# A change to a kernel

A Trainium2 kernel in raw Bass. Each change is traced through the code before it is run; then its result is given, and at the end why.

## The inputs

From the reference program:

~~~python
kernel_name = 'mk_xattn_seq_d4_seqx_r4_b56f73'
~~~

The reference program's inputs, by name, type and shape:

~~~text
x: float32 [4, 512, 512]
ctx_2048: float32 [4, 1601, 512]
mask_BxS2_bf1: bool [4, 1601]
mask_Bx1xSxS2_ff0: float32 [4, 1, 512, 1601]
mask_BxS2_ik0: int32 [4, 1601]
L0_xattn_ln1_w: float32 [512]
L0_xattn_ln1_b: float32 [512]
L0_xattn_ln2_w: float32 [512]
L0_xattn_ln2_b: float32 [512]
L0_xattn_maa_x: float32 [512]
L0_xattn_maa_w1: float32 [512, 160]
L0_xattn_maa_w2: float32 [5, 32, 512]
L0_xattn_maa_stack: float32 [5, 512]
L0_xattn_time_decay: float32 [512]
L0_xattn_decay_w1: float32 [512, 64]
L0_xattn_decay_w2: float32 [64, 512]
L0_xattn_faaaa: float32 [32, 16]
L0_xattn_Wr: float32 [512, 512]
L0_xattn_Wk: float32 [512, 512]
L0_xattn_Wv: float32 [512, 512]
L0_xattn_Wg: float32 [512, 512]
L0_xattn_Wo: float32 [512, 512]
L0_xattn_gn_w: float32 [512]
L0_xattn_gn_b: float32 [512]
L0_xattn_ffn_maa_k: float32 [512]
L0_xattn_ffn_maa_r: float32 [512]
L0_xattn_ffn_Wk: float32 [512, 512]
L0_xattn_ffn_Wr: float32 [512, 512]
L0_xattn_ffn_Wv: float32 [512, 512]
L1_xattn_Wq: float32 [512, 512]
L1_xattn_Wk: float32 [512, 512]
L1_xattn_Wv: float32 [512, 512]
L1_xattn_Wo: float32 [512, 512]
L1_xattn_ln_gamma: float32 [512]
L1_xattn_ln_beta: float32 [512]
L1_xattn_gate: float32 [1]
L2_xattn_Wq: float32 [512, 512]
L2_xattn_bq: float32 [512]
L2_xattn_Wk: float32 [512, 128]
L2_xattn_bk: float32 [128]
L2_xattn_Wv: float32 [512, 128]
L2_xattn_bv: float32 [128]
L2_xattn_Wo: float32 [512, 512]
L2_xattn_bo: float32 [512]
L2_xattn_gamma: float32 [512]
L2_xattn_beta: float32 [512]
L3_xattn_q_w: float32 [512, 512]
L3_xattn_q_b: float32 [512]
L3_xattn_kv_w: float32 [512, 1024]
L3_xattn_kv_b: float32 [1024]
L3_xattn_out_w: float32 [512, 512]
L3_xattn_out_b: float32 [512]
L3_xattn_postnorm_w: float32 [512]
L3_xattn_mlp_w1: float32 [512, 2048]
L3_xattn_mlp_b1: float32 [2048]
L3_xattn_mlp_w2: float32 [2048, 512]
L3_xattn_mlp_b2: float32 [512]
~~~

## The kernel

This version passes the check below. Parts that the changes do not touch are left out, as marked.

~~~python
from contextlib import ExitStack
import concourse.bass as bass
from concourse import mybir
F32, F16 = mybir.dt.float32, mybir.dt.float16
U8, I32 = mybir.dt.uint8, mybir.dt.int32
ALU, ACT, AX = mybir.AluOpType, mybir.ActivationFunctionType, mybir.AxisListType
P = 128
B, T, E = 4, 512, 512
C = E // P
S2 = 1601
KT = 512
FULL, TAIL = S2 // KT, S2 % KT
HS = 16
MASKED = 32768.0
QUAD = 4
class Phase:
    def __init__(self, nc, ctx, tag):
        self.nc, self.ctx, self.tag, self.sems = nc, ctx, tag, []
    def sb(self, name, shape, dt=F32):
        return self.ctx.enter_context(self.nc.sbuf_tensor(f"{self.tag}_{name}", shape, dt))
    def ps(self, name, shape, dt=F32):
        return self.ctx.enter_context(self.nc.psum_tensor(f"{self.tag}_{name}", shape, dt))
    def sem(self, name):
        s = self.ctx.enter_context(self.nc.semaphore(f"{self.tag}_{name}"))
        self.sems.append(s)
        return s
    def renew(self):
        numbers = sorted(s.num for s in self.sems)
        if numbers[-1] - numbers[0] + 1 == len(numbers):
            self.nc.sync.sem_clear(range(numbers[0], numbers[-1] + 1))
        else:
            for s in self.sems:
                self.nc.sync.sem_clear(s)
        self.nc.all_engine_barrier()
class Chain:
    def __init__(self, eng, sem):
        self.eng, self.sem, self.n = eng, sem, 0
# ... lines 38 to 71 left out
    ph = Phase(nc, ctx, "const")
    k = {}
    k["mean"] = ph.sb("mean", [P, P])
    k["ones"] = ph.sb("ones", [P, P])
    k["eps5"] = ph.sb("eps5", [P, 1])
    k["eps6"] = ph.sb("eps6", [P, 1])
    k["ident"] = ph.sb("ident", [P, P])
# ... lines 79 to 82 left out
    loaded, made, step, stored = ph.sem("loaded"), ph.sem("made"), ph.sem("step"), ph.sem("stored")
    with ExitStack() as short:
        rows = Phase(nc, short, "masks")
# ... lines 86 to 90 left out
        block = short.enter_context(nc.Block())
# ... lines 92 to 122 left out
        ph = Phase(nc, ctx, "mix")
# ... lines 124 to 140 left out
        loaded, product, drained, step = ph.sem("loaded"), ph.sem("product"), ph.sem("drained"), ph.sem("step")
        normed, squared, shifted, mixedup, ready = (ph.sem(n) for n in ("normed", "squared", "shifted", "mixedup", "ready"))
        centred, decays = ph.sem("centred"), ph.sem("decays")
        stored = [ph.sem(f"stored{i}") for i in range(2)]
# ... lines 145 to 149 left out
            def _(sp):
                load_weights(sp, loaded, [(W[n][:], chunked(w[n + "0"])) for n in W] + [
                    (w1[:], chunked(w["maa_w1"])), (w2[:], w["maa_w2"][0:P, :]), (w2g[:], w["maa_w2"][P:P + 32, :]),
                    (dw1[:], chunked(w["decay_w1"])), (dw2[:], w["decay_w2"]), (lnw[:], column(w["ln1_w"])),
                    (lnb[:], column(w["ln1_b"])), (mx[:], column(w["maa_x"])), (td[:], column(w["time_decay"])),
                    (stack[:], w["maa_stack"])])
# ... lines 156 to 169 left out
                def _(sp):
                    sp.dma_start(x[:], w["x_t"][b].rearrange("(c p) t -> p c t", p=P)).then_inc(loaded, 16)
                    sp.dma_start(prev[:], w["prev1"][b]).then_inc(loaded, 16)
                    for n, i in enumerate(ORDER):
                        sp.wait_ge(drained, first["own", i] + (1 + C if i == 1 else C))
                        if i == 1:
                            sp.wait_ge(decays, 1)
                        sp.dma_start(w[DEST[i]][b].rearrange("c p t -> p c t"), y[n % 2][:]).then_inc(stored[n % 2], 16)
                    sp.wait_ge(stored[0], 16 * 3)
                    sp.wait_ge(stored[1], 16 * 2)
# ... lines 180 to 189 left out
                    def mix(i):
                        for c in range(C):
                            f = slice(c * P, (c + 1) * P)
                            if i < 4:
                                r = slice(32 * i, 32 * i + 32)
                                group([(w2[r, f], th[r, :])])
                            else:
                                group([(w2g[:, f], thg[:])])
# ... lines 198 to 221 left out
                    def mix(n, i):
                        dst = (sq, u)[n % 2]
                        if n >= 2:
                            act.wait_ge(mixedup, n - 1)
                        for c in range(C):
                            drain(dst[:, c, :], ACT.Identity, bias=stack[:, i, c:c + 1])
# ... lines 228 to 273 left out
        ph = Phase(nc, ctx, "scan")
# ... lines 275 to 284 left out
        acc = ph.ps("acc", [P, 2, T])
        pb = ph.ps("pb", [P, T])
        loaded = [ph.sem(f"loaded{i}") for i in range(2)]
        first, spread, mul, scanned, zdone, reduced, rukdone, bonused, outdone, step, seeded = (
            ph.sem(n) for n in ("first", "spread", "mul", "scanned", "zdone", "reduced", "rukdone", "bonused", "outdone", "step", "seeded"))
        stored = [ph.sem(f"stored{i}") for i in range(2)]
        with nc.Block() as block:
            @block.sync
            def _(sp):
                load_weights(sp, first, [(bonus[:], column(w["faaaa"]))])
        ph.renew()
        LAG = 2
# ... lines 297 to 340 left out
                def _(act):
                    act.wait_ge(first, 16)
                    for n in range(C * HS):
                        if n >= 3:
                            act.wait_ge(zdone, n - 2)
                            act.wait_ge(scanned, n - 2)
                        nc.scalar.activation(S[n % 3][:, 0:1], s0[:, n // HS, n % HS:n % HS + 1],
                                             ACT.Identity).then_inc(seeded, 1)
                @block.gpsimd
                def _(pool):
                    for n in range(C * HS):
                        pool.wait_ge(scanned, n + 1)
                        if n >= 3:
                            pool.wait_ge(reduced, n - 2)
                        nc.gpsimd.tensor_tensor(Z[n % 3][:], src["r"][n // HS % 2][:], S[n % 3][:, 0:T],
                                                ALU.mult).then_inc(zdone, 1)
# ... lines 357 to 392 left out
def norm_drains(nc, act, drain, mean, centred_x, squares, std, eps, centred, squared, n=T):
# ... lines 394 to 407 left out
def split_store(sp, sem, w, name, b, rows, hi, lo, cols=slice(0, T)):
    n = cols.stop - cols.start if isinstance(cols, slice) else T
    for part, half in (("hi", hi), ("lo", lo)):
# ... lines 411 to 414 left out
        ph = Phase(nc, ctx, "ffn")
# ... lines 416 to 418 left out
        att, gate, x, gmean, gstd, sq, o = (big(n) for n in ("att", "gate", "x", "gmean", "gstd", "sq", "o"))
# ... lines 420 to 424 left out
        loaded, product, drained, step = ph.sem("loaded"), ph.sem("product"), ph.sem("drained"), ph.sem("step")
        gcentred, gsquared, gated, residual, centred, squared, normed, mixed, relu2, done, halves, stored = (
            ph.sem(n) for n in ("gcentred", "gsquared", "gated", "residual", "centred", "squared", "normed", "mixed",
                                "relu2", "done", "halves", "stored"))
        with nc.Block() as block:
            @block.sync
            def _(sp):
                load_weights(sp, loaded, [(W[n][:], chunked(w[n])) for n in W] + [(vec[n][:], w[n]) for n in vec])
# ... lines 433 to 529 left out
        self.hi, self.lo = hi, lo
# ... lines 531 to 541 left out
            def _(sp):
                load_weights(sp, loaded, [(stage, src) for stage, (_, src) in zip(stages, round_)])
            @block.vector
            def _(dve):
                dve.wait_ge(loaded, 16 * len(round_))
                for i, (stage, (dst, _)) in enumerate(zip(stages, round_)):
                    nc.vector.tensor_scalar(dst.hi, stage, WSCALE, None, ALU.mult).then_inc(high, 1)
                    dve.wait_ge(high, i + 1)
                    nc.vector.scalar_tensor_tensor(dst.lo, stage, WSCALE, dst.hi, ALU.mult, ALU.subtract).then_inc(done, 1)
                dve.wait_ge(done, len(round_))
# ... lines 552 to 554 left out
        ph = Phase(nc, ctx, "ctx")
# ... lines 556 to 567 left out
        hi, lo = ([ph.sb(f"{n}{i}", [P, C, KT], F16) for i in range(2)] for n in ("hi", "lo"))
# ... lines 569 to 572 left out
        loaded, product, drained, step = ph.sem("loaded"), ph.sem("product"), ph.sem("drained"), ph.sem("step")
        centred, squared, normed, halves = (ph.sem(n) for n in ("centred", "squared", "normed", "halves"))
        ph.splitting = ph.sem("high"), ph.sem("low")
        xsplit, asplit = ph.sem("xsplit"), ph.sem("asplit")
        arrived = [ph.sem(f"arrived{i}") for i in range(2)]
        stored = {n: ph.sem(f"stored_{n}") for n in ("k1", "k2", "k3")}
# ... lines 579 to 582 left out
            def _(sp):
                load_weights(sp, loaded, [(vec[n][:], w[n]) for n in vec] + [(row[n][:], w[n].unsqueeze(0)) for n in row])
            @block.vector
            def _(dve):
                nc.vector.memset(scaled_one[:], WSCALE).then_inc(step, 1)
# ... lines 588 to 754 left out
def attention(nc, w, k, layer, add=False):
    dh = 16 if layer == 2 else 32
    latents = T if layer == 3 else 0
    NK = latents + S2
    NT = -(-NK // P)
    quads = E // dh // QUAD
    KH = 1 if layer == 2 else QUAD
    HALF = [("hi", "hi"), ("hi", "lo"), ("lo", "hi")] + ([("lo", "lo")] if dh == 16 else [])
    STACK = len(HALF) * dh
    WITH_ONES = layer == 2
    BANKS = 1 if WITH_ONES else 2
    RING1, RING2 = (4, 3) if WITH_ONES else (3, 3)
    MROW = P - 1
    PIECES = -(-NK // T)
    PIECE = -(-NK // PIECES)
    UNITS = QUAD * C * PIECES
    PER = -(-(UNITS + 1) // (NT - 2))
    END1 = UNITS // PER
    NB = 3
    OUTS = QUAD if dh < 32 else 1
    NP = 2 if WITH_ONES else 3
    PH = QUAD - 1
    PADDS, DADDS = PH * (NT - 1), NT - 1
    with ExitStack() as ctx:
        ph = Phase(nc, ctx, f"att{layer}{'m' if add else ''}")
        VC = 32 if WITH_ONES else P
        Q = [ph.sb(f"q{i}", [P, QUAD, T], F16) for i in range(NB)]
        K = [ph.sb(f"k{i}", [P, KH, NK], F16) for i in range(NB)]
        V = [ph.sb(f"v{i}", [P, NT, VC]) for i in range(NB)]
        prob = [ph.sb(f"prob{i}", [P, QUAD, T]) for i in range(NP)]
        acc = [ph.sb(f"acc{i}", [P, QUAD, T]) for i in range(0 if WITH_ONES else 2)]
        part = ph.sb("part", [P, QUAD * C, PIECES])
        top = ph.sb("top", [P, QUAD * C])
        topT = ph.sb("topT", [QUAD * C, P], F32 if add else F16)
        sums_sb = ph.sb("sums_sb", [P, T])
        recip, spread, out = ph.sb("recip", [P, T]), ph.sb("spread", [P, T]), ph.sb("out", [P, T])
        scores1 = ph.ps("scores1", [P, RING1, T])
        scores2 = ph.ps("scores2", [P, RING2, T])
        sums = ph.ps("sums", [P, BANKS, T])
        if add:
# ... lines 795 to 797 left out
            summed = ph.sb("summed", [P, RING2, T])
            maxima = [ph.sb(f"maxima{i}", [P, QUAD, T]) for i in range(NB)]
        added, padded, dadded, denom = (ph.sem(n) for n in ("added", "padded", "dadded", "denom"))
        fixed, loaded = ph.sem("fixed"), [ph.sem(f"loaded{i}") for i in range(NB)]
        scored, reduced, maxed, turned, rounded, topout, topsent, cleared = (
            ph.sem(n) for n in ("scored", "reduced", "maxed", "turned", "rounded", "topout", "topsent", "cleared"))
        shifted, masked, exped, mixdone, evacuated, normed, stored, step = (
            ph.sem(n) for n in ("shifted", "masked", "exped", "mixdone", "evacuated", "normed", "stored", "step"))
        def once(b):
            with nc.Block() as block:
                @block.vector
                def _(dve):
                    for i in range(NB):
                        nc.vector.memset(Q[i][:], 0.0).then_inc(cleared, 1)
                        nc.vector.memset(K[i][:], 0.0).then_inc(cleared, 1)
                @block.sync
                def _(sp):
# ... lines 815 to 821 left out
                    if add:
                        full = NT - 1
# ... lines 824 to 828 left out
        LOADS = 2 * len(HALF) + 2 + (0 if layer == 2 else 1) + (4 if latents else 0)
        def load(sp, j, i):
            def go(dst, src):
                sp.dma_start(dst, src).then_inc(loaded[i], 16)
            rows = bass.ds(j * (QUAD * dh), QUAD * dh)
# ... lines 834 to 840 left out
            lt, full = latents // P, S2 // P
# ... lines 842 to 846 left out
            if layer != 2:
                km = w[f"km{layer}"].rearrange("b g s -> (b g) s")[j]
                go(K[i][STACK:STACK + 1, :, latents:], km.unsqueeze(0).unsqueeze(0).broadcast_to([1, KH, S2]))
        def run(j, steps, left=None):
# ... lines 851 to 857 left out
            with nc.Block() as block:
                @block.sync
                def _(sp):
# ... lines 861 to 863 left out
                    for s, (p2, p1, ld) in enumerate(plan):
# ... lines 865 to 868 left out
                        if s:
                            sp.wait_ge(normed, s)
                            rows = w[f"o{layer}"][bass.ds(plan[s - 1][0][0] * (QUAD * dh), QUAD * dh)]
# ... lines 872 to 883 left out
                    if steps:
                        sp.wait_ge(normed, steps)
                        rows = w[f"o{layer}"][bass.ds(plan[-1][0][0] * (QUAD * dh), QUAD * dh)]
# ... lines 887 to 896 left out
                def _(pe):
                    seen1 = 0
                    for s, (p2, p1, _) in enumerate(plan):
                        def pass1():
# ... lines 901 to 903 left out
                            for u in range(UNITS + 1):
# ... lines 905 to 911 left out
                                else:
                                    h, c, piece = u // (C * PIECES), u // PIECES % C, u % PIECES
                                    k0, k1 = piece * PIECE, min(NK, (piece + 1) * PIECE)
# ... lines 915 to 918 left out
                        one = pass1() if p1 else iter(())
                        if p2:
# ... lines 921 to 924 left out
                            def shift(kt, h):
                                n = (s * NT + kt) * QUAD + h
                                kw = min(P, NK - kt * P)
                                if n >= RING2:
                                    pe.wait_ge(masked if add else exped, n - RING2 + 1)
                                nc.tensor.matmul(scores2[0:kw, n % RING2, :],
                                                 K[i][0:used, 0 if KH == 1 else h, kt * P:kt * P + kw],
                                                 Q[i][0:used, h, :], start=True, stop=True).then_inc(shifted, 1)
                            def mix(t):
                                kw = min(P, NK - t * P)
# ... lines 935 to 938 left out
                                for h in range(QUAD):
                                    v0 = 0 if KH == 1 else 32 * h
                                    ins = nc.tensor.matmul(sums[32 * h:32 * h + 32, 0, :], V[i][0:kw, t, v0:v0 + 32],
                                                           pr[0:kw, h, :], start=t == 0, stop=t == NT - 1,
                                                           tile_position=(0, 32 * h))
                                ins.then_inc(mixdone, 1)
                            def denominators(of):
# ... lines 946 to 949 left out
                                for h in range(QUAD):
                                    ins = nc.tensor.matmul(sums[32 * h:32 * h + 32, 1, :], k["ones"][:, 0:32],
                                                           acc[of % 2][:, h, :], start=True, stop=True,
                                                           tile_position=(0, 32 * h))
# ... lines 954 to 975 left out
                def _(act):
                    for s, (p2, p1, _) in enumerate(plan):
# ... lines 978 to 983 left out
                        for kt in range(NT if p2 else 0):
# ... lines 985 to 991 left out
                            kw = min(P, NK - kt * P)
# ... lines 993 to 1002 left out
                def _(pool):
                    for g in range(0 if BANKS == 1 else steps * NT):
                        s, kt = g // NT, g % NT
                        if kt == 0:
                            continue
                        kw = min(P, NK - kt * P)
                        if kt == 1 and s >= 2:
                            pool.wait_ge(denom, s - 1)
                        for h in range(PH):
# ... lines 1012 to 1015 left out
                            so_far = prob[(g - 1) % NP] if kt == 1 else acc[s % 2]
# ... lines 1017 to 1019 left out
                def _(dve):
                    link = Chain(dve, step)
                    def normalise(s):
# ... lines 1023 to 1035 left out
                    def add_up(s, kt):
                        g, kw, h = s * NT + kt, min(P, NK - kt * P), QUAD - 1
# ... lines 1038 to 1042 left out
                        so_far = prob[(g - 1) % NP] if kt == 1 else acc[s % 2]
# ... lines 1044 to 1046 left out
                    for s, (p2, p1, _) in enumerate(plan):
                        def pass1():
                            for u in range(UNITS):
                                h, c, piece = u // (C * PIECES), u // PIECES % C, u % PIECES
                                n = s * (UNITS + 1) + u
                                k0, k1 = piece * PIECE, min(NK, (piece + 1) * PIECE)
                                dve.wait_ge(scored, s * UNITS + u + 1)
                                dst, src = part[:, h * C + c, piece:piece + 1], scores1[:, n % RING1, 0:k1 - k0]
                                if add:
                                    if n >= RING1:
                                        dve.wait_ge(reduced, n - RING1 + 1)
                                    nc.vector.tensor_tensor_reduce(
                                        out=junk[:, n % RING1, 0:k1 - k0], in0=src, in1=mask[:, c, k0:k1], scale=1.0,
                                        scalar=-3.0e38, op0=ALU.add, op1=ALU.max, accum_out=dst).then_inc(reduced, 1)
                                else:
                                    nc.vector.reduce_max(dst, src, AX.X).then_inc(reduced, 1)
# ... lines 1063 to 1067 left out
                            dve.wait_ge(reduced, s * (UNITS + 1) + UNITS)
                            nc.vector.reduce_max(top[:], part[:], AX.X).then_inc(maxed, 1)
                            yield
                            dve.wait_ge(rounded, s + 1)
                            dve.wait_ge(maxed, s + 1)
                            nc.vector.memset(part[:], 0.0).then_inc(reduced, 1)
                            yield
                        one = pass1() if p1 else iter(())
                        if p2 and add:
                            units = UNITS + 1 if p1 else 0
                            if s:
                                dve.wait_ge(topsent, 16 * s)
                            for kt in range(NT):
                                kw = min(P, NK - kt * P)
                                budget = min(PER, units)
                                units -= budget
                                for h in range(QUAD):
                                    n = (s * NT + kt) * QUAD + h
                                    dve.wait_ge(shifted, n + 1)
                                    if n >= RING2:
                                        dve.wait_ge(exped, n - RING2 + 1)
                                    nc.vector.tensor_tensor(summed[0:kw, n % RING2, :], scores2[0:kw, n % RING2, :],
                                                            mask_t[0:kw, kt, :], ALU.add).then_inc(added, 1)
                                    dve.wait_ge(added, n + 1)
                                    nc.vector.tensor_tensor(summed[0:kw, n % RING2, :], summed[0:kw, n % RING2, :],
                                                            maxima[p2[1]][0:kw, h, :], ALU.subtract).then_inc(masked, 1)
# ... lines 1094 to 1096 left out
                                for _ in range(budget):
                                    next(one, None)
                        for _ in one:
                            pass
                        for _ in pending:
                            pass
                        if p2:
                            if BANKS == 2:
                                for kt in range(max(1, (UNITS - 1 - 2) // PER if p1 else 1), NT):
                                    add_up(s, kt)
                            dve.wait_ge(mixdone, NT * (s + 1))
                            if s:
                                dve.wait_ge(normed, s)
                            nc.vector.tensor_copy(sums_sb[:], sums[:, 0, :]).then_inc(evacuated, 1)
                            dve.wait_ge(evacuated, s + 1)
                            pending = normalise(s)
                    for _ in pending:
                        pass
            ph.renew()
        def whole(first, count):
            turn = NB * (1 if add else 2)
            bodies = (count - 2) // turn
            run(first, 0)
            with nc.Fori(0, bodies) as i:
                run(first + i * turn, turn)
            rest = count - bodies * turn
            run(first + bodies * turn, rest, rest)
        if add:
            with nc.Fori(0, B) as b:
                once(b)
                whole(b * quads, quads)
# ... lines 1128 to 1133 stand in the diff
        m = [ph.sb(f"m{i}", [P, C, S2]) for i in range(2)]
        ends = ph.sb("ends", [P, 2 * B])
        odd, count = ph.sb("odd", [P, 2 * B]), ph.sb("count", [P, 2 * B])
        seen, flag = ph.sb("seen", [P, 1]), ph.sb("flag", [P, 1], I32)
        psum = ph.ps("psum", [P, T])
        loaded = [ph.sem(f"loaded{i}") for i in range(2)]
        reduced, marked, summed, made, step, stored = (
            ph.sem(n) for n in ("reduced", "marked", "summed", "made", "step", "stored"))
        with nc.Block() as block:
            @block.sync
            def _(sp):
                for b in range(B):
                    if b >= 2:
                        sp.wait_ge(reduced, 2 * (b - 1))
                    sp.dma_start(m[b % 2][:], w["mask2"][b].rearrange("(c p) s -> p c s", p=P)).then_inc(loaded[b % 2], 16)
                sp.wait_ge(made, 1)
                sp.dma_start(w["anymask"], flag[0:1, :]).then_inc(stored, 16)
                sp.wait_ge(stored, 16)
            @block.tensor
            def _(pe):
                pe.wait_ge(marked, 1)
                nc.tensor.matmul(psum[:, 0:2 * B], k["ones"][:], odd[:], start=True, stop=True).then_inc(summed, 1)
            @block.vector
            def _(dve):
                link = Chain(dve, step)
                for b in range(B):
                    dve.wait_ge(loaded[b % 2], 16 * (b // 2 + 1))
                    flat = m[b % 2][:].rearrange("p c s -> p (c s)")
                    nc.vector.reduce_max(ends[:, 2 * b:2 * b + 1], flat, AX.X).then_inc(reduced, 1)
                    nc.vector.tensor_reduce(ends[:, 2 * b + 1:2 * b + 2], flat, AX.X, ALU.min).then_inc(reduced, 1)
                dve.wait_ge(reduced, 2 * B)
                nc.vector.tensor_scalar(odd[:], ends[:], 0.0, None, ALU.not_equal).then_inc(marked, 1)
                dve.wait_ge(summed, 1)
# ... lines 1167 to 1172 left out
def attention2(nc, w, k):
    some = masks_at_all(nc, w, k)
    with nc.If(some == 0):
        attention(nc, w, k, 2)
    with nc.Else():
        attention(nc, w, k, 2, add=True)
def scratch(nc, w):
    def dram(name, shape, dt=F32):
        w[name] = nc.dram_tensor(name, shape, dt).ap()
    for n in "rkvwg":
        dram("s_" + n, [B, C, P, T])
    dram("s_att", [B, C, P, T])
    for n in ("km1", "km3"):
        dram(n, [B, QUAD, S2], F16)
    for n in ("x1", "x2", "x3"):
        dram(n, [B, E, T])
    for n in ("o1", "o2", "o3"):
        dram(n, [B * E, T])
    for j in (1, 2, 3):
        for part in ("hi", "lo"):
            dram(f"q{j}{part}", [B * E, T], F16)
    for j, rows in ((1, E), (2, P), (3, E)):
        for part in ("hi", "lo"):
            dram(f"k{j}{part}", [B * rows, S2], F16)
    for part in ("hi", "lo"):
        dram(f"kx{part}", [B * E, T], F16)
    dram("v1", [B * QUAD, S2, P])
    dram("v2", [B * 8, S2, HS])
    dram("v3", [B * QUAD, S2, P])
    dram("vx", [B * QUAD, T, P])
# ... lines 1203 to 1208 stand in the diff
        W = {n: ph.sb(n, [P, C, E]) for n in ("Wo1", "Wq2")}
        bq, gate = ph.sb("bq", [P, C]), ph.sb("gate", [P, 1])
        o, x, y, q = (ph.sb(n, [P, C, T]) for n in ("o", "x", "y", "q"))
        qhi, qlo = ph.sb("qhi", [P, C, T], F16), ph.sb("qlo", [P, C, T], F16)
        psum = ph.ps("psum", [P, 8, T])
        loaded, product, drained, step = ph.sem("loaded"), ph.sem("product"), ph.sem("drained"), ph.sem("step")
        done, halves, stored = ph.sem("done"), ph.sem("halves"), ph.sem("stored")
        with nc.Block() as block:
            @block.sync
            def _(sp):
                load_weights(sp, loaded, [(W[n][:], chunked(w[n])) for n in W] + [
                    (bq[:], w["bq2"]), (gate[:], w["gate1"].unsqueeze(0).broadcast_to([P, 1]))])
            @block.scalar
            def _(act):
                act.wait_ge(loaded, 64)
                nc.scalar.activation(gate[:], gate[:], ACT.Tanh).then_inc(step, 1)
                nc.scalar.activation(bq[:], bq[:], ACT.Identity, scale=HS ** -0.5).then_inc(step, 1)
        ph.renew()
        with nc.Fori(0, B) as b:
            with nc.Block() as block:
                @block.sync
                def _(sp):
                    sp.dma_start(o[:], rows_of(w["o1"], b)).then_inc(loaded, 16)
                    sp.dma_start(x[:], rows_of(w["x1"], b)).then_inc(loaded, 16)
                    sp.wait_ge(done, 1)
                    sp.dma_start(rows_of(w["x2"], b), x[:]).then_inc(stored, 16)
                    sp.wait_ge(halves, 2)
                    split_store(sp, stored, w, "q2", b, E, qhi, qlo)
                    sp.wait_ge(stored, 48)
                @block.tensor
                def _(pe):
                    group = Banks(nc, pe, psum, product, drained)
                    pe.wait_ge(loaded, 32)
                    for i in range(C):
                        group([(W["Wo1"][:, c, i * P:(i + 1) * P], o[:, c, :]) for c in range(C)])
                    pe.wait_ge(done, 1)
                    for i in range(C):
                        group([(W["Wq2"][:, c, i * P:(i + 1) * P], x[:, c, :]) for c in range(C)])
                @block.scalar
                def _(act):
                    drain = Drains(nc, act, psum, product, drained)
                    for c in range(C):
                        drain(y[:, c, :], ACT.Identity, scale=gate[:])
                    for c in range(C):
                        drain(q[:, c, :], ACT.Identity, scale=HS ** -0.5, bias=bq[:, c:c + 1])
                @block.vector
                def _(dve):
                    dve.wait_ge(loaded, 32)
                    dve.wait_ge(drained, C)
                    nc.vector.tensor_tensor(x[:], x[:], y[:], ALU.add).then_inc(done, 1)
                    dve.wait_ge(drained, 2 * C)
                    nc.vector.tensor_copy(qhi[:], q[:]).then_inc(halves, 1)
                    dve.wait_ge(halves, 1)
                    nc.vector.tensor_tensor(qlo[:], q[:], qhi[:], ALU.subtract).then_inc(halves, 1)
            ph.renew()
def between_2_3(nc, w, k):
    with ExitStack() as ctx:
        ph = Phase(nc, ctx, "mid2")
# ... lines 1267 to 1270 left out
        hi, lo = ([ph.sb(f"{n}{i}", [P, C, T], F16) for i in range(2)] for n in ("hi", "lo"))
# ... lines 1272 to 1274 left out
        loaded, product, drained, step = ph.sem("loaded"), ph.sem("product"), ph.sem("drained"), ph.sem("step")
        residual, centred, squared, normed, halves, stored = (
# ... lines 1277 to 1279 left out
            def _(sp):
                load_weights(sp, loaded, [(W[n][:], chunked(w[n])) for n in W] + [(vec[n][:], w[n]) for n in vec]
                             + [(bv[:], w["v_b3"].unsqueeze(0))])
            @block.scalar
            def _(act):
                act.wait_ge(loaded, 16 * (len(W) + len(vec) + 1))
                nc.scalar.activation(vec["q_b3"][:], vec["q_b3"][:], ACT.Identity, scale=1.0 / 32).then_inc(step, 1)
# ... lines 1287 to 1348 left out
def final(nc, w, k, out):
    with ExitStack() as ctx:
        ph = Phase(nc, ctx, "mlp")
# ... lines 1352 to 1358 left out
        loaded, product, drained, step = ph.sem("loaded"), ph.sem("product"), ph.sem("drained"), ph.sem("step")
        residual, squared, normed, done, stored = (ph.sem(n) for n in ("residual", "squared", "normed", "done", "stored"))
        with nc.Block() as block:
            @block.sync
            def _(sp):
                load_weights(sp, loaded, [(wo[:], chunked(w["out_w3"])), (w1[:], chunked(w["mlp_w13"])),
                                          (w2[:], chunked(w["mlp_w23"]))] + [(vec[n][:], w[n]) for n in vec])
        ph.renew()
        with nc.Fori(0, B) as b:
            with nc.Block() as block:
                @block.sync
                def _(sp):
                    sp.dma_start(o[:], rows_of(w["o3"], b)).then_inc(loaded, 16)
                    sp.dma_start(x3[:], rows_of(w["x3"], b)).then_inc(loaded, 16)
                    sp.wait_ge(done, 1)
                    sp.dma_start(rows_of(out, b), x3[:]).then_inc(stored, 16)
                    sp.wait_ge(stored, 16)
                @block.tensor
                def _(pe):
# ... lines 1378 to 1383 left out
                    pe.wait_ge(normed, C)
# ... lines 1385 to 1390 left out
                def _(act):
                    drain = Drains(nc, act, psum, product, drained)
                    for c in range(C):
                        drain(y[:, c, :], ACT.Identity, bias=vec["out_b3"][:, c:c + 1])
# ... lines 1395 to 1399 left out
                    for c in range(C):
                        drain(sq[:, c, :], ACT.Identity, bias=vec["mlp_b23"][:, c:c + 1])
                @block.vector
                def _(dve):
# ... lines 1404 to 1406 left out
                    nc.vector.tensor_tensor(x[:], x3[:], y[:], ALU.add).then_inc(residual, 1)
                    dve.wait_ge(residual, 1)
                    dve.wait_ge(drained, C + 1)
                    link(nc.vector.reciprocal(std[:], std[:]))
                    link(nc.vector.tensor_tensor(x[:], x[:], bc(std[:], C), ALU.mult))
                    for c in range(C):
                        nc.vector.tensor_scalar(y[:, c, :], x[:, c, :], vec["postnorm_w3"][:, c:c + 1], None,
                                                ALU.mult).then_inc(normed, 1)
                    dve.wait_ge(drained, 2 * C + 1 + F)
                    nc.vector.tensor_tensor(x3[:], x3[:], sq[:], ALU.add).then_inc(done, 1)
            ph.renew()
def build(nc, w, out):
    with ExitStack() as ctx:
        w = dict(w)
        scratch(nc, w)
        k = setup(nc, ctx, w)
        rwkv_inputs(nc, w, k)
# ... lines 1424 to 1434 stand in the diff
    import concourse.bacc as bacc
    from concourse import mybir as _mybir
    from concourse.bass_utils import run_bass_kernel_spmd
    nc = bacc.Bacc("TRN2", target_bir_lowering=False, num_devices=1)
    arrays = {f"in_{name}": a for name, a in layout(inputs).items()}
    w = {}
    for name, a in arrays.items():
        w[name[3:]] = nc.dram_tensor(name, a.shape, _mybir.dt.from_np(a.dtype), kind="ExternalInput").ap()
    out = nc.dram_tensor("out_t", (B, E, T), F32, kind="ExternalOutput").ap()
    build(nc, w, out)
    r = run_bass_kernel_spmd(nc, [arrays], core_ids=[0])
    return np.ascontiguousarray(np.transpose(r.results[0]["out_t"], (0, 2, 1)))
def layout(inputs):
    import numpy as np
    def tr(a):
        return np.ascontiguousarray(np.swapaxes(a, -1, -2))
# ... lines 1451 to 1457 left out
    ctx = g["ctx_2048"]
    o = {"x_t": tr(g["x"]), "ctx_t": tr(ctx)}
    for j in (0, 1):
        o[f"prev{j}"] = np.ascontiguousarray(ctx[:, j, :].reshape(B, C, P).transpose(0, 2, 1))
    o["state"] = np.ascontiguousarray(ctx[:, 2:2 + HS, :]).reshape(B, E, HS)
# ... lines 1463 to 1505 left out
~~~

## The check

Each version is built for the chip and then run in the instruction-level simulator with its race detector on. The run must end, and the outputs must be finite and agree with the reference within bounds. A version can fail by a data race, a semaphore race, a deadlock, NaN or inf, wrong values, a read of memory that it has not written, or a refusal by the build. The simulator fills memory that was never written with NaN and refuses most reads of bytes that still belong to an earlier tile.

## Change 1, to the kernel above

~~~diff
--- before.py
+++ after.py
@@ -1128,6 +1128,343 @@
         else:
             once(None)
             whole(0, B * quads)
+def cross_attention(nc, w, k, layer):
+    dh = 32
+    latents = T if layer == 3 else 0
+    NK = latents + S2
+    NT = -(-NK // P)
+    N = B * C
+    G = N * NT
+    HALF = [("hi", "hi"), ("hi", "lo"), ("lo", "hi")]
+    MASK = len(HALF) * dh
+    TOP = MASK + 1
+    PIECES = -(-NK // T)
+    PIECE = -(-NK // PIECES)
+    UNITS = QUAD * C * PIECES
+    RING1, RING2, NB, NP = 3, 3, 4, 4
+    LEAD, TURN, LAG = 5, 6, 2
+    AHEAD = UNITS + LEAD * UNITS // NT
+    PH = 2
+    PADDS = NT - 1
+    PAIRS = -(-NT // 2)
+    LOADS = 2 * len(HALF) + 1 + (len(HALF) if latents else 0)
+    VLOADS = 3 if latents else 2
+    def pieces_by(g):
+        return min(N * UNITS, AHEAD + (g + 1) * UNITS // NT)
+    def turn_after(q):
+        return min(N * UNITS, (q + 1) * UNITS + TURN)
+    def kw(kt):
+        return min(P, NK - kt * P)
+    with ExitStack() as ctx:
+        ph = Phase(nc, ctx, f"att{layer}")
+        Q = [ph.sb(f"q{i}", [P, QUAD, T], F16) for i in range(NB)]
+        K = [ph.sb(f"k{i}", [P, QUAD, NK], F16) for i in range(NB)]
+        V = [ph.sb(f"v{i}", [P, NT, P]) for i in range(2)]
+        prob = [ph.sb(f"prob{i}", [P, QUAD, T]) for i in range(NP)]
+        acc = [ph.sb(f"acc{i}", [P, PH, T]) for i in range(2)]
+        part = [ph.sb(f"part{i}", [P, QUAD * C, PIECES]) for i in range(2)]
+        top = [ph.sb(f"top{i}", [P, QUAD * C]) for i in range(2)]
+        topT = [ph.sb(f"topT{i}", [QUAD * C, P], F16) for i in range(2)]
+        sums_sb = [ph.sb(f"sums_sb{i}", [P, T]) for i in range(2)]
+        den_sb = [ph.sb(f"den_sb{i}", [P, T]) for i in range(2)]
+        total_sb = [ph.sb(f"total_sb{i}", [PH * 32, T]) for i in range(2)]
+        folded = [ph.sb(f"folded{i}", [P, 2, T // 32]) for i in range(2)]
+        recip = [ph.sb(f"recip{i}", [P, T // 32]) for i in range(2)]
+        spread = ph.sb("spread", [P, T])
+        out = [ph.sb(f"out{i}", [P, T]) for i in range(2)]
+        scores1 = ph.ps("scores1", [P, RING1, T])
+        scores2 = ph.ps("scores2", [P, RING2, T])
+        sums = ph.ps("sums", [P, T])
+        den = ph.ps("den", [P, T])
+        fixed, cleared = ph.sem("fixed"), ph.sem("cleared")
+        loaded = [ph.sem(f"loaded{i}") for i in range(NB)]
+        vloaded = [ph.sem(f"vloaded{i}") for i in range(2)]
+        scored, reduced, maxed, turned, rounded = (ph.sem(n) for n in ("scored", "reduced", "maxed", "turned", "rounded"))
+        topsent = [ph.sem(f"topsent{i}") for i in range(2)]
+        shifted, exped, mixdone, dendone, padded, totalled = (
+            ph.sem(n) for n in ("shifted", "exped", "mixdone", "dendone", "padded", "totalled"))
+        sumsout, denout, totalout = ph.sem("sumsout"), ph.sem("denout"), ph.sem("totalout")
+        gathered, summed, inverted, parked, broadcast, normed = (
+            ph.sem(n) for n in ("gathered", "summed", "inverted", "parked", "broadcast", "normed"))
+        stored = [ph.sem(f"stored{i}") for i in range(2)]
+        recips = w["recips"]
+        bank = {}
+        with nc.Block() as block:
+            @block.sync
+            def _(sp):
+                def load_keys(s):
+                    i = s % NB
+                    rows = slice(s * P, (s + 1) * P)
+                    for n, (qp, kp) in enumerate(HALF):
+                        r = slice(n * dh, (n + 1) * dh)
+                        sp.dma_start(Q[i][r], w[f"q{layer}{qp}"][rows].rearrange("(h d) t -> d h t", d=dh)).then_inc(loaded[i], 16)
+                        sp.dma_start(K[i][r, :, latents:],
+                                     w[f"k{layer}{kp}"][rows].rearrange("(h d) t -> d h t", d=dh)).then_inc(loaded[i], 16)
+                        if latents:
+                            sp.dma_start(K[i][r, :, 0:latents],
+                                         w[f"kx{kp}"][rows].rearrange("(h d) t -> d h t", d=dh)).then_inc(loaded[i], 16)
+                    sp.dma_start(K[i][MASK:MASK + 1, :, latents:], w[f"km{layer}"][s // C].unsqueeze(0)).then_inc(loaded[i], 16)
+                def load_values(s):
+                    i, lt, full = s % 2, latents // P, S2 // P
+                    v = w[f"v{layer}"]
+                    if latents:
+                        sp.dma_start(V[i][:, 0:lt], w["vx"][s].rearrange("(c p) d -> p c d", p=P)).then_inc(vloaded[i], 16)
+                    sp.dma_start(V[i][:, lt:lt + full], v[s, 0:full * P].rearrange("(c p) d -> p c d", p=P)).then_inc(vloaded[i], 16)
+                    sp.dma_start(V[i][0:S2 - full * P, lt + full], v[s, full * P:S2]).then_inc(vloaded[i], 16)
+                def send_top(s):
+                    sp.wait_ge(rounded, s + 1)
+                    sp.dma_start(Q[s % NB][TOP:TOP + 1], topT[s % 2][:]).then_inc(topsent[s % 2], 16)
+                def fold(s):
+                    i = s % 2
+                    sp.wait_ge(denout, s + 1)
+                    if s >= 2:
+                        sp.wait_ge(summed, s - 1)
+                    for o in range(2):
+                        sp.dma_start(folded[i][64:P, o, :], den_sb[i][64 * o:64 * o + 64:32, :]).then_inc(gathered, 16)
+                    sp.wait_ge(totalout, s + 1)
+                    sp.dma_start(folded[i][0:64, 0, :], total_sb[i][0:64:32, :]).then_inc(gathered, 16)
+                def spread_out(s):
+                    sp.wait_ge(inverted, s + 1)
+                    flat = recips[s % 2].rearrange("h (r e) -> (h r) e", e=T // 32)
+                    sp.dma_start(flat, recip[s % 2][:]).then_inc(parked, 16)
+                    sp.wait_ge(parked, 16 * (s + 1))
+                    if s:
+                        sp.wait_ge(normed, s)
+                    sp.dma_start(spread[:], recips[s % 2].unsqueeze(1).broadcast_to([QUAD, 32, T])).then_inc(broadcast, 16)
+                def store(s):
+                    sp.wait_ge(normed, s + 1)
+                    sp.dma_start(w[f"o{layer}"][s * P:(s + 1) * P], out[s % 2][:]).then_inc(stored[s % 2], 16)
+                sp.wait_ge(cleared, NB if latents else 0) if latents else None
+                load_keys(0)
+                for i in range(NB):
+                    sp.dma_start(K[i][TOP:TOP + 1], w["c_k"][0:QUAD * NK].rearrange("(o h s) -> o h s", o=1, h=QUAD)).then_inc(fixed, 16)
+                    sp.dma_start(Q[i][MASK:MASK + 1], w["c_q"].rearrange("(o h s) -> o h s", o=1, h=QUAD)).then_inc(fixed, 16)
+                load_values(0)
+                load_keys(1)
+                send_top(0)
+                load_values(1)
+                load_keys(2)
+                load_keys(3)
+                for s in range(N):
+                    if s:
+                        if s + 3 < N:
+                            sp.wait_ge(shifted, s * NT * QUAD)
+                            load_keys(s + 3)
+                        if s + 1 < N:
+                            sp.wait_ge(mixdone, s * NT)
+                            load_values(s + 1)
+                        fold(s - 1)
+                        spread_out(s - 1)
+                    if s + 1 < N:
+                        send_top(s + 1)
+                    if s:
+                        store(s - 1)
+                fold(N - 1)
+                spread_out(N - 1)
+                store(N - 1)
+                for i in range(2):
+                    sp.wait_ge(stored[i], 16 * N // 2)
+            @block.tensor
+            def _(pe):
+                freed, taken = {}, 0
+                def take(what, sem, value):
+                    nonlocal taken
+                    b = taken % RING1
+                    taken += 1
+                    if b in freed:
+                        pe.wait_ge(*freed[b])
+                    freed[b] = (sem, value)
+                    bank[what] = b
+                    return b
+                def turn(q):
+                    b = take(("top", q), rounded, q + 1)
+                    pe.wait_ge(maxed, q + 1)
+                    nc.tensor.transpose(scores1[0:QUAD * C, b, 0:P], top[q % 2][:], k["ident"][:]).then_inc(turned, 1)
+                def pass1():
+                    due = 0
+                    for p in range(N * UNITS):
+                        q, u = divmod(p, UNITS)
+                        i = q % NB
+                        if u == 0:
+                            pe.wait_ge(loaded[i], 16 * LOADS * (q // NB + 1))
+                        h, c, piece = u // (C * PIECES), u // PIECES % C, u % PIECES
+                        k0 = min(piece * PIECE, NK - PIECE)
+                        b = take(("piece", p), reduced, p + 1)
+                        nc.tensor.matmul(scores1[:, b, 0:PIECE], Q[i][0:TOP, h, c * P:(c + 1) * P], K[i][0:TOP, h, k0:k0 + PIECE],
+                                         start=True, stop=True).then_inc(scored, 1)
+                        while due < N and p + 1 == turn_after(due):
+                            turn(due)
+                            due += 1
+                        yield
+                def shift(s, kt, h):
+                    n = (s * NT + kt) * QUAD + h
+                    if n >= RING2:
+                        pe.wait_ge(exped, n - RING2 + 1)
+                    i = s % NB
+                    nc.tensor.matmul(scores2[0:kw(kt), n % RING2, :], K[i][0:TOP + 1, h, kt * P:kt * P + kw(kt)], Q[i][0:TOP + 1, h, :],
+                                     start=True, stop=True).then_inc(shifted, 1)
+                def mix(s, kt):
+                    g = s * NT + kt
+                    if kt == 0:
+                        pe.wait_ge(vloaded[s % 2], 16 * VLOADS * (s // 2 + 1))
+                        if s:
+                            pe.wait_ge(sumsout, s)
+                    pe.wait_ge(exped, (g + 1) * QUAD)
+                    for h in range(QUAD):
+                        ins = nc.tensor.matmul(sums[32 * h:32 * h + 32, :], V[s % 2][0:kw(kt), kt, 32 * h:32 * h + 32],
+                                               prob[g % NP][0:kw(kt), h, :], start=kt == 0, stop=kt == NT - 1,
+                                               tile_position=(0, 32 * h))
+                    ins.then_inc(mixdone, 1)
+                def count(s, kt):
+                    if kt <= 1 and s:
+                        pe.wait_ge(denout, s)
+                    for t in range(kt - kt % 2, kt + 1):
+                        for a in range(QUAD - PH):
+                            r = 64 * (t % 2) + 32 * a
+                            ins = nc.tensor.matmul(den[r:r + 32, :], k["ones"][0:kw(t), 0:32], prob[(s * NT + t) % NP][0:kw(t), PH + a, :],
+                                                   start=t < 2, stop=t >= NT - 2, tile_position=(0, r))
+                    ins.then_inc(dendone, 1)
+                def total(s):
+                    b = take(("total", s), totalout, s + 1)
+                    pe.wait_ge(padded, (s + 1) * PADDS)
+                    for h in range(PH):
+                        ins = nc.tensor.matmul(scores1[32 * h:32 * h + 32, b, :], k["ones"][:, 0:32], acc[s % 2][:, h, :],
+                                               start=True, stop=True, tile_position=(0, 32 * h))
+                    ins.then_inc(totalled, 1)
+                pe.wait_ge(fixed, 16 * 2 * NB)
+                one = pass1()
+                issued = 0
+                while issued < AHEAD:
+                    next(one)
+                    issued += 1
+                for g in range(G + LAG):
+                    s, kt = divmod(g, NT)
+                    if g < G:
+                        if kt == 0:
+                            pe.wait_ge(topsent[s % 2], 16 * (s // 2 + 1))
+                        for h in range(QUAD):
+                            shift(s, kt, h)
+                            if issued < pieces_by(g):
+                                next(one)
+                                issued += 1
+                    if g >= LAG:
+                        ms, mk = divmod(g - LAG, NT)
+                        mix(ms, mk)
+                        if mk % 2 or mk == NT - 1:
+                            count(ms, mk)
+                    while g < G and issued < pieces_by(g):
+                        next(one)
+                        issued += 1
+                    if s and s < N and kt == 4:
+                        total(s - 1)
+                for _ in one:
+                    pass
+                total(N - 1)
+            @block.scalar
+            def _(act):
+                def drain(s):
+                    i = s % 2
+                    act.wait_ge(mixdone, (s + 1) * NT)
+                    if s >= 2:
+                        act.wait_ge(normed, s - 1)
+                    nc.scalar.activation(sums_sb[i][:], sums[:], ACT.Identity).then_inc(sumsout, 1)
+                    act.wait_ge(dendone, (s + 1) * PAIRS)
+                    if s >= 2:
+                        act.wait_ge(gathered, 48 * (s - 1))
+                    nc.scalar.activation(den_sb[i][:], den[:], ACT.Identity).then_inc(denout, 1)
+                def drain_total(s):
+                    act.wait_ge(totalled, s + 1)
+                    nc.scalar.activation(total_sb[s % 2][:], scores1[0:PH * 32, bank["total", s], :], ACT.Identity).then_inc(totalout, 1)
+                def round_top(q):
+                    act.wait_ge(turned, q + 1)
+                    if q >= 2:
+                        act.wait_ge(topsent[q % 2], 16 * (q // 2))
+                    nc.scalar.activation(topT[q % 2][:], scores1[0:QUAD * C, bank["top", q], 0:P], ACT.Identity).then_inc(rounded, 1)
+                rounds = 0
+                while rounds < N and turn_after(rounds) <= AHEAD:
+                    round_top(rounds)
+                    rounds += 1
+                for g in range(G):
+                    s, kt = divmod(g, NT)
+                    if kt == LAG and s:
+                        drain(s - 1)
+                    if g >= NP:
+                        os, ok = divmod(g - NP, NT)
+                        act.wait_ge(mixdone, g - NP + 1)
+                        act.wait_ge(dendone, os * PAIRS + ok // 2 + 1)
+                        act.wait_ge(padded, os * PADDS + max(1, ok))
+                    for h in range(QUAD):
+                        n = g * QUAD + h
+                        act.wait_ge(shifted, n + 1)
+                        nc.scalar.activation(prob[g % NP][0:kw(kt), h, :], scores2[0:kw(kt), n % RING2, :], ACT.Exp).then_inc(exped, 1)
+                    while rounds < N and turn_after(rounds) <= pieces_by(g):
+                        round_top(rounds)
+                        rounds += 1
+                    if kt == 5 and s:
+                        drain_total(s - 1)
+                drain(N - 1)
+                drain_total(N - 1)
+            @block.gpsimd
+            def _(pool):
+                for g in range(G):
+                    s, kt = divmod(g, NT)
+                    if kt == 0:
+                        continue
+                    pool.wait_ge(exped, g * QUAD + PH)
+                    if kt == 1 and s >= 2:
+                        pool.wait_ge(totalled, s - 1)
+                    if kt > 1:
+                        pool.wait_ge(padded, s * PADDS + kt - 1)
+                    so_far = prob[(g - 1) % NP] if kt == 1 else acc[s % 2]
+                    nc.gpsimd.tensor_tensor(acc[s % 2][0:kw(kt)], so_far[0:kw(kt), 0:PH, :], prob[g % NP][0:kw(kt), 0:PH, :],
+                                            ALU.add).then_inc(padded, 1)
+            @block.vector
+            def _(dve):
+                if latents:
+                    for i in range(NB):
+                        nc.vector.memset(K[i][MASK:MASK + 1, :, 0:latents], 0.0).then_inc(cleared, 1)
+                for i in range(2):
+                    nc.vector.memset(folded[i][0:64, 1, :], 0.0).then_inc(cleared, 1)
+                def reduce(p):
+                    q, u = divmod(p, UNITS)
+                    hc, piece = divmod(u, PIECES)
+                    dve.wait_ge(scored, p + 1)
+                    if u == 0 and q >= 2:
+                        dve.wait_ge(maxed, q - 1)
+                    nc.vector.reduce_max(part[q % 2][:, hc, piece:piece + 1], scores1[:, bank["piece", p], 0:PIECE], AX.X).then_inc(reduced, 1)
+                    if u == UNITS - 1:
+                        dve.wait_ge(reduced, p + 1)
+                        if q >= 2:
+                            dve.wait_ge(turned, q - 1)
+                        nc.vector.reduce_max(top[q % 2][:], part[q % 2][:], AX.X).then_inc(maxed, 1)
+                def invert(s):
+                    i = s % 2
+                    dve.wait_ge(gathered, 48 * (s + 1))
+                    nc.vector.tensor_tensor(folded[i][:, 0, :], folded[i][:, 0, :], folded[i][:, 1, :], ALU.add).then_inc(summed, 1)
+                    dve.wait_ge(summed, s + 1)
+                    if s >= 2:
+                        dve.wait_ge(parked, 16 * (s - 1))
+                    nc.vector.reciprocal(recip[i][:], folded[i][:, 0, :]).then_inc(inverted, 1)
+                def normalise(s):
+                    i = s % 2
+                    dve.wait_ge(broadcast, 16 * (s + 1))
+                    dve.wait_ge(sumsout, s + 1)
+                    if s >= 2:
+                        dve.wait_ge(stored[i], 16 * (s // 2))
+                    nc.vector.tensor_tensor(out[i][:], sums_sb[i][:], spread[:], ALU.mult).then_inc(normed, 1)
+                p = 0
+                for g in range(-1, G):
+                    s, kt = divmod(g, NT)
+                    while p < (AHEAD if g < 0 else pieces_by(g)):
+                        reduce(p)
+                        p += 1
+                    if g >= NT and kt == 9:
+                        invert(s - 1)
+                    if g >= NT and kt == 12:
+                        normalise(s - 1)
+                invert(N - 1)
+                normalise(N - 1)
+        ph.renew()
 def masks_at_all(nc, w, k):
     with ExitStack() as ctx:
         ph = Phase(nc, ctx, "anymask")
@@ -1203,6 +1540,7 @@
     dram("tops", [QUAD * C, P], F16)
     dram("anymask", [1, 1], I32)
     dram("tops_f32", [QUAD * C, P])
+    dram("recips", [2, QUAD, T])
 def between_1_2(nc, w, k):
     with ExitStack() as ctx:
         ph = Phase(nc, ctx, "mid1")
@@ -1424,11 +1762,11 @@
         recurrence(nc, w, k)
         rwkv_outputs(nc, w, k)
         context_keys(nc, w, k)
-        attention(nc, w, k, 1)
+        cross_attention(nc, w, k, 1)
         between_1_2(nc, w, k)
         attention2(nc, w, k)
         between_2_3(nc, w, k)
-        attention(nc, w, k, 3)
+        cross_attention(nc, w, k, 3)
         final(nc, w, k, out)
 def kernel(**inputs):
     import numpy as np
~~~

### Trace

1. The hunks, in order.
 - Hunk 1 adds `cross_attention`. Buffers: `Q`/`K` rings of 4, `V` of 2, `prob` of 4, `acc`, `part`, `top`, `topT`, `sums_sb`, `den_sb`, `total_sb`, `folded`, `recip`, `spread`, `out`. PSUM: `scores1` (3 banks), `scores2` (3), `sums` (1), `den` (1). About 32 semaphores and one `nc.Block()` with five engine programs.
 - Hunk 2 adds the DRAM tensor `recips` [2, 4, 512].
 - Hunk 3 calls `cross_attention` for layers 1 and 3 in place of `attention`.

2. Constants for layer 1: NK=1601, NT=13, N=16, G=208, PIECES=4, PIECE=401, UNITS=64, AHEAD=64+5*64//13=88, PADDS=12, PAIRS=7. For layer 3: NK=2113, NT=17, PIECES=5, PIECE=423, UNITS=80, AHEAD=80+400//17=103, PADDS=16, PAIRS=9.

3. Space. PSUM is 3+3+1+1=8 banks, the whole of it; the old function also used 3+3+2=8. SBUF per partition, layer 3: Q 16384, K 67616, V 17408, prob 32768, acc 8192, the small tiles about 1.7 KB, and the T-wide fp32 tiles 18432. The sum is about 162 KB of roughly 208 KiB, which leaves room for the constants.

4. Are all contraction rows written? Pass 1 reads rows 0:97 and `shift` reads rows 0:98. Rows 0..95 come from the HALF loads and row 96 from `km` and `c_q`. Row 97 comes from `c_k` and `topT`. For layer 3, `K[i][96:97, :, 0:latents]` is memset on VectorE before `sp.wait_ge(cleared, NB ...)`. The PE waits `fixed` 16*8, `loaded[i]` 16*LOADS and `topsent`. LOADS is 7 or 10, matching 3 Q + 3 K (+3 kx) + 1. No row is left unwritten.

5. Are the `prob` slots reused safely? ScalarE at g waits for `mixdone` g-3, for the `dendone` pair holding tile g-4, and for `padded`. For g=4 these are mixdone 1, dendone 1 and padded 1; tile 0 was read by mix(0), count(0,1) and the pool add at kt=1. For ok=12 in block 0 they are dendone 7 and padded 12. All readers are covered.

6. Is `den` accumulation right? Even tiles write quadrants 0 and 32, odd tiles 64 and 96. `start=t < 2` starts each quadrant once, and the Trainium skill's PSUM page states that clearing is per bank and quadrant, so the four groups do not clear each other. `count(s,1)` waits `denout` s. This is sound.

7. The fold path. `fold(s)` adds 48 to `gathered`, and fold(s+1) follows `spread_out(s)`, which waits `inverted` s+1. The counts of different steps therefore do not mix. Overwriting `folded[i]` is behind `inverted` for s-2 through the sync program. Head order 0,1 (total) then 2,3 (den) matches `(h r) e`. Several of these DMAs have sides of different shape and equal element count (2x512 to 64x16). The Trainium skill does not say whether the builder minds, so nothing is rested on that.

8. The `scores1` ring. `take` rotates over three banks, and the PE waits for the release recorded by the last user of the bank: `freed[b] = (sem, value)`. A piece is released by VectorE (`reduced`). A turn is released by ScalarE (`rounded`), and a total by ScalarE (`totalout`). The third take after a turn or a total blocks the PE until ScalarE has drained it. Can ScalarE reach that drain without further PE work?

9. The turns first. turn_after(1)=134. pieces_by(8)=88+9*64//13=132 and pieces_by(9)=88+49=137. At g=9 piece 132 follows shift h=0, and piece 133 with turn(1) follows h=1. Piece 134 follows h=2 and piece 135 follows h=3. Piece 136 is the third take, in the `while` after the mix. It waits for `rounded` 2, which ScalarE gives after its four exps at g=9. All four shifts are already issued, so this closes.

10. The totals. The PE runs `if s and s < N and kt == 4: total(s - 1)` at the end of the iteration. First time: s=1, kt=4, g=17. Pieces issued by then: pieces_by(17)=88+18*64//13=88+88=176. Turns issued: those at 70 and 134 (the next is 198), so taken=178. `total(0)` takes bank 178%3=1 and records `(totalout, 1)` there. Its own inputs, `padded` 12, come from GpSimd on tiles already exponentiated, so it issues.

11. Next PE iteration, g=18 (kt=5). pieces_by(18)=88+19*64//13=88+93=181, so five pieces are due. The loop is `shift(s, kt, h)` and then `next(one)` while pieces remain:
 - h=0: shift, then piece 176, take 179, bank 2.
 - h=1: shift, then piece 177, take 180, bank 0.
 - h=2: shift, then piece 178, take 181, bank 1. `take` emits `pe.wait_ge(totalout, 1)`.
 - h=3: its shift, n=18*4+3=75, comes after that wait in the PE program.

12. Who raises `totalout` to 1? Only `drain_total(0)`, and ScalarE calls it at `if kt == 5 and s:`, after the loop `for h in range(QUAD)` of g=18. That loop waits `act.wait_ge(shifted, n + 1)` with n=75 for h=3, so `shifted` must reach 76. The PE has issued shifts only to n=74, making `shifted` 75 at most. ScalarE therefore waits for shift 75, while the PE waits for `totalout` before it issues shift 75.

13. Could anything break the cycle? `totalout` has no other increment, and `shifted` has none outside `shift`. The wait sits in the PE's own instruction stream ahead of the matmul of shift 75. The Trainium skill's TensorE page allows only weight loads to be pulled ahead, while matmuls stay in program order. Pieces are not exhausted either (181 of 1024). `turn` adds no take between 176 and 181 that would shift the ring. The cycle holds on every schedule.

14. Does layer 3 differ? After total(0) at g=21, pieces_by(21)=103+22*80//17=206 and pieces_by(22)=103+108=211, again five pieces, the third before shift h=3. The same cycle would occur there, but layer 1 is met first.

15. Earlier faults before g=18 in layer 1. `Q` row 97 is written by DMA while pass 1 reads rows 0:97, which is disjoint. `topT` reuse waits `topsent`, and `part` and `top` reuse wait `maxed` and `turned`. `sums` is drained at kt=2 before the next block's mix (`sumsout` s); PE mix(1,0) waits there at g=15 after its four shifts at g=15, and ScalarE's drain(0) at the start of g=15 needs only mixdone 13, issued at g=14, and dendone 7. That one does not cycle.

16. Weighing: memory ordering and counts hold where they can be read, and the mismatched DMA shapes remain an unsettled point for the build. The certain fault is the PE/ScalarE cycle at g=18: the third `scores1` take after `total(0)` needs `totalout`, and ScalarE's `drain_total(0)` needs a shift queued behind that wait. The forecast is a hang in layer 1.

Verdict before the run: it deadlocks (chance of passing: 4 in 100).

### Result

The version deadlocked.

~~~text
DeadlockException: Deadlock detected!
simulate(): machine quiescent with 56 timeline(s) still parked — deadlock:
  core 0 I-12286: parked on SemWait { wait: SyncWait { sync_type: semaphore, id: 189, ant_name: Some("att1_exped"), wait_mode: sem_ge_imm, wait_value: Some(78), wait_reg: None }, receive_overhead_ns: 8 }
  core 0 I-13176: parked on SemWait { wait: SyncWait { sync_type: semaphore, id: 181, ant_name: Some("att1_scored"), wait_mode: sem_ge_imm, wait_value: Some(179), wait_reg: None }, receive_overhead_ns: 7 }
  core 0 I-4073: parked on SemWait { wait: SyncWait { sync_type: semaphore, id: 196, ant_name: Some("att1_totalout"), wait_mode: sem_ge_imm, wait_value: Some(1), wait_reg: None }, receive_overhead_ns: 0 }
[cut]
~~~

## Trying a fix

Steps 10 to 13 found it: the third printed wait, `att1_totalout` 1, is the PE's before piece 178; VectorE's `att1_scored` 179 awaits that piece, and GpSimd's `att1_exped` 78 is 19*4+2. `drain_total` must therefore precede the exponentials of `kt` 5, in both layers.

~~~diff
--- before.py
+++ after.py
@@ -1401,5 +1401,5 @@
                         round_top(rounds)
                         rounds += 1
-                    if kt == 5 and s:
+                    if kt == 4 and s:
                         drain_total(s - 1)
                 drain(N - 1)
~~~

ScalarE now drains the total after its g=17 exponentials. The PE needs no later exponential to issue that total, so shift 75 is no longer needed for `totalout`. Turns due by g=17 are rounded first on ScalarE and issued first on the PE, and `drain` at `kt` 2 still guards `total_sb`. The remaining risk is a fault past g=18, such as VectorE reading the `folded` zeros without a wait on `cleared`. Chance of passing: 77 in 100.

The patched version passed the check.

The run passes with both layers' calls in place, so draining after the exps of `kt` 4 cures the cycle; the patched version was not run on a chip. "is the PE's" is unproven: `fold(0)` also waits for `totalout` 1. "must therefore precede the exponentials" is too strong: a drain before the wait for shift h=3 would do.

## Why change 1 failed

The rule comes from the code: each engine stops at a wait in its own stream, so the release of a `scores1` bank may need nothing that TensorE issues after the take that waits for it. Before the change, `denominators` wrote bank 1 of `sums`, outside the `scores1` ring, so no denominator matmul held a bank that pass 1 needed. The TensorE page keeps matmuls in program order, so a chip would hang too (not run).

The trace in hindsight. The forecast was right. Steps 10 to 13 decided it, and their numbers recount: 88+88=176 pieces plus 2 turns makes take 178. ScalarE's wait for `shifted` 76 is not among the printed lines. Step 7's doubt about DMA sides of different shape is settled for the build and simulator: the patched version keeps those lines and passes. The trace left the `folded` memsets unexamined: in layer 1 nothing waits on `cleared`, and in layer 3 the wait of 4 covers only the `K` memsets, which step 16's "memory ordering and counts hold" passes over. The patched version leaves them so, and the checker did not object. Before `invert(0)` reads those zeros, VectorE runs many reductions issued after the memsets and waits on `reduced` for some of them, so no fault is shown there. Step 14's layer 3 cycle was not reached by the failing run, and the patched line serves both layers.

To carry over. When several kinds of user share a PSUM ring in one engine's stream, find for each slot the take that waits for its release, and check that the releasing engine's earlier waits need nothing issued after that take.
